# A change to a kernel

A Trainium2 kernel in raw Bass. Each change is traced through the code before it is run; then its result is given, and at the end why.

## The inputs

The reference program's inputs, by name, type and shape:

~~~text
x: float32 [4, 256, 256]
ctx_2048: float32 [4, 1601, 256]
pos_BxS2: int32 [4, 1601]
itok_BxS_4096_4607: int32 [4, 256]
mask_BxS2_bk0: bool [4, 1601]
L0_attn_qn_g: float32 [256]
L0_attn_qn_b: float32 [256]
L0_attn_kvn_g: float32 [256]
L0_attn_kvn_b: float32 [256]
L0_attn_Wq: float32 [256, 256]
L0_attn_bq: float32 [256]
L0_attn_Wkv: float32 [256, 512]
L0_attn_bkv: float32 [512]
L0_attn_Wo: float32 [256, 256]
L0_attn_bo: float32 [256]
L0_attn_ln_g: float32 [16]
L0_attn_ln_b: float32 [16]
L0_ffn_w_fc: float32 [1024, 256]
L0_ffn_w_proj: float32 [256, 1024]
L1_attn_norm_scale: float32 [256]
L1_attn_conv_w: float32 [256, 1, 4]
L1_attn_conv_b: float32 [256]
L1_attn_in_proj_w: float32 [768, 256]
L1_attn_dt_bias: float32 [256]
L1_attn_head_mix: float32 [16, 16]
L1_attn_out_proj_w: float32 [256, 256]
L1_xattn_Wq: float32 [2048, 256]
L1_xattn_Wk: float32 [512, 256]
L1_xattn_Wv: float32 [512, 256]
L1_xattn_Wo: float32 [256, 2048]
L1_xattn_q_norm_w: float32 [128]
L1_xattn_k_norm_w: float32 [128]
L1_ffn_w_gate: float32 [256, 8]
L1_ffn_wi_0: float32 [8, 256, 128]
L1_ffn_wi_1: float32 [8, 256, 128]
L1_ffn_wo: float32 [8, 128, 256]
~~~

## The kernel

This version passes the check below. Parts that the changes do not touch are left out, as marked.

~~~python
import math
from contextlib import ExitStack
import numpy as np
import concourse.bass as bass
from concourse import mybir
ALU = mybir.AluOpType
ACT = mybir.ActivationFunctionType
F32 = mybir.dt.float32
BF16 = mybir.dt.bfloat16
F16 = mybir.dt.float16
I32 = mybir.dt.int32
U32 = mybir.dt.uint32
U8 = mybir.dt.uint8
AX_X = mybir.AxisListType.X
P = 128
BATCH, SEQ, DM = 4, 256, 256
QT = SEQ // P
TILES = BATCH * QT
TOK = BATCH * SEQ
DC = DM // P
# ... lines 21 to 23 left out
FF = 4 * DM
FC = FF // P
MASKED = -1.0e30
class Stage:
    def __init__(self, nc, name):
        self.nc, self.name, self.ctx, self.numbers = nc, name, ExitStack(), []
    def __enter__(self):
        self.ctx.__enter__()
        return self
    def __exit__(self, *a):
        if self.numbers and a[0] is None:
            self.rewind()
        return self.ctx.__exit__(*a)
    def sb(self, name, shape, dt=F32):
        return self.ctx.enter_context(self.nc.sbuf_tensor(f"{self.name}_{name}", shape, dt))
    def banks(self):
        return self.ctx.enter_context(self.nc.psum_tensor(f"{self.name}_banks", [P, 8, 512], F32))
    def sem(self, name):
        s = self.ctx.enter_context(self.nc.semaphore(f"{self.name}_{name}"))
        self.numbers.append(s.num)
        return s
    def rewind(self):
        numbers, runs = sorted(self.numbers), []
        for n in numbers:
            if runs and runs[-1][1] == n:
                runs[-1][1] = n + 1
            else:
                runs.append([n, n + 1])
        for first, end in runs:
            self.nc.all_engine_barrier(sems_to_clear=range(first, end))
def chain(engine, sem):
    done = [0]
    def link(ins):
        done[0] += 1
        ins.then_inc(sem, 1)
        engine.wait_ge(sem, done[0])
# ... lines 60 to 62 left out
        last = nc.vector.bn_aggr(mean_var[:, t, :], stats[:, t, :])
# ... lines 64 to 68 left out
def self_attention(nc, x, const, w):
    with Stage(nc, "self") as st:
        sb, sem = st.sb, st.sem
        ps = st.banks()
        PAD = 32
        GROUPS = HEADS // 4
        UNITS_SELF = BATCH * GROUPS
        WIDE = P + SEQ
        ident, ident_b, half_pi = const["ident"], const["ident_b"], const["half_pi"]
# ... lines 78 to 86 left out
        causal = sb("causal", [P, SEQ])
        ones = sb("ones", [P, PAD + HD0])
# ... lines 89 to 91 left out
        size = sb("size", [P, 3, TILES])
# ... lines 93 to 107 left out
        sm = sb("sm", [P, 3, 4, WIDE])
        mx = sb("mx", [P, 4, QT, 4])
        inv = sb("inv", [P, P])
        p_t = sb("p_t", [P, 2, 4 * WIDE])
# ... lines 112 to 117 stand in the diff
        qkv_ready, qk_taken, v_taken, one_ready = sem("qkv_ready"), sem("qk_taken"), sem("v_taken"), sem("one_ready")
        rot_ready, squared, hvar_ready, hrs_done, hinv_ready = sem("rot_ready"), sem("squared"), sem("hvar_ready"), sem("hrs_done"), sem("hinv_ready")
# ... lines 120 to 124 left out
        with nc.Block() as block:
            @block.sync
            def _(sp):
                sp.dma_start(x[:], w["x"].rearrange("b (t p) d -> p (b t) d", p=P)).then_inc(x_loaded, 16)
                sp.dma_start(ident[:], w["ident"]).then_inc(x_loaded, 16)
                for dst, src in (
# ... lines 131 to 140 left out
                    (wave[:, 0], w["cos"]),
                    (wave[:, 1], w["sin"]),
                ):
# ... lines 144 to 149 stand in the diff
                        sp.dma_start(ln_cols[PAD * j:PAD * j + HD0, n:n + 1], w[col].rearrange("(d o) -> d o", o=1)).then_inc(cols_loaded, 16)
                for j in range(4):
# ... lines 152 to 155 left out
            def _(gp):
# ... lines 157 to 159 left out
                gp.wait_ge(loaded, 16 * 12)
# ... lines 161 to 169 left out
                for u in range(UNITS_SELF):
                    for t in range(QT):
                        part = sm[:, u % 3, :, t * P:t * P + (t + 1) * P]
                        gp.wait_ge(mx_ready, QT * u + t + 1)
                        nc.gpsimd.tensor_tensor(part, part, bcast(mx[:, u % 4, t, :], 2, (t + 1) * P), ALU.subtract).then_inc(lowered, 1)
            @block.vector
            def _(ve):
                link = chain(ve, dve_step)
                nc.vector.memset(half_pi[:], math.pi / 2)
# ... lines 179 to 184 stand in the diff
                for t in range(TILES):
                    last = nc.vector.bn_stats(stats[:, t, :], x[:, t, :])
# ... lines 187 to 189 left out
                link(nc.vector.tensor_scalar(size[:, 0, :], mean_var[:, :, 1], 1e-5, None, ALU.add))
                link(nc.vector.reciprocal(size[:, 0, :], size[:, 0, :]))
                link(nc.vector.tensor_tensor(size[:, 1, :], size[:, 0, :], mean_var[:, :, 1], ALU.mult))
                nc.vector.tensor_scalar(size[:, 1, :], size[:, 1, :], float(DM) * float(HD0) ** -0.5, None, ALU.mult).then_inc(size_ready, 1)
                ve.wait_ge(rs_done, 1)
                link(nc.vector.reciprocal(rs[:, 2, :], rs[:, 1, :]))
                for t in range(TILES):
                    nc.vector.tensor_scalar(xn[:, t, :], x[:, t, :], mean_var[:, t, 0:1], rs[:, 2, t:t + 1],
                                            ALU.subtract, ALU.mult).then_inc(xn_ready, 1)
                nc.vector.tensor_copy(ident_b[:], ident[:]).then_inc(ident_ready, 1)
                ve.wait_ge(loaded, 16 * 12)
# ... lines 201 to 206 left out
                def wave_of(t, n):
                    if n == 0:
                        ve.wait_ge(turn_ready, t + 1)
                        ve.wait_ge(qkv_ready, t + 1)
# ... lines 211 to 227 left out
                def invert(t):
# ... lines 229 to 231 left out
                    nc.vector.reciprocal(hinv[:, t % 2, :], hstat[:, t % 2, 3, :]).then_inc(hinv_ready, 1)
                for t in range(TILES):
# ... lines 234 to 236 left out
                    wave_of(t, 1).then_inc(qk_taken, 1)
                    ve.wait_ge(qk_taken, t + 1)
# ... lines 239 to 244 stand in the diff
                        ve.wait_ge(probs_t, u - 2)
                    for t in range(QT):
                        span = slice(t * P, t * P + (t + 1) * P)
                        for i in range(4):
                            last = nc.vector.tensor_tensor_reduce(sm[:, u % 3, i, span], ps[:, 4 + i, span], causal[:, SEQ - (t + 1) * P:SEQ],
# ... lines 250 to 275 left out
            def _(ac):
# ... lines 277 to 279 left out
                nc.scalar.activation(size[:, 2, :], size[:, 1, :], ACT.Sqrt).then_inc(size_done, 1)
                ac.wait_ge(size_done, 1)
                ac.wait_ge(loaded, 16 * 12)
# ... lines 283 to 298 left out
                def copy_turned(t):
# ... lines 300 to 303 left out
                    for n, turned in enumerate((q_t, k_t)):
                        last = nc.scalar.activation(turned[:, :, t * P:(t + 1) * P], bank[:, n], ACT.Identity, bias=ln_cols[:, 1:2],
                                                    scale=ln_cols[:, 0:1])
                    last.then_inc(qkt_ready, 1)
# ... lines 308 to 320 stand in the diff
                    flat = sm[:, u % 3].rearrange("p i n -> p (i n)")
                    nc.scalar.activation(flat, flat, ACT.Exp, scale=float(HD0) ** -0.5).then_inc(probs_ready, 1)
                def copy_pt(u):
# ... lines 324 to 326 left out
                    nc.scalar.copy(p_t[:, u % 2, :], ps[:, 0:3, :].rearrange("p a n -> p (a n)")).then_inc(pt_ready, 1)
# ... lines 328 to 333 left out
            def _(pe):
                for b in range(BATCH):
                    pe.wait_ge(xn_ready, 2 * b + 2)
                    for c in range(DC):
                        for q in range(QT):
                            last = nc.tensor.transpose(ps[:, b, c * SEQ + q * P:c * SEQ + (q + 1) * P],
                                                       xn[:, b * QT + q, c * P:(c + 1) * P], ident[:])
                    last.then_inc(xt_ready, 1)
                def project(t):
                    pe.wait_ge(qin_ready, t // QT + 1)
                    pe.wait_ge(kvin_ready, t // QT + 1)
                    if t >= 2:
# ... lines 346 to 351 stand in the diff
                        for c in range(DC):
                            nc.tensor.matmul(dst, src[:, c, tok], wt[:, c, :], start=(c == 0), stop=False)
                        last = nc.tensor.matmul(dst, one_row[:], bias, start=False, stop=True)
                    last.then_inc(qkv_ready, 1)
# ... lines 356 to 363 left out
                pe.wait_ge(loaded, 16 * 12)
# ... lines 365 to 436 left out
CTX_TILES = CTX_FULL + 1
# ... lines 438 to 440 left out
            "raw": st.sb("raw", [P, 1024]),
# ... lines 442 to 446 left out
def memory_attention(nc, x, const, a, w, kept):
    with Stage(nc, "memory") as st:
        sb, sem = st.sb, st.sem
        ps = st.banks()
        TURNS = 4
        raw_t = sb("raw_t", [P, 2, DC, CTX])
        raw = sb("raw", [P, 2, CTX_TILES, DM])
# ... lines 454 to 469 left out
        p_t = [sb(f"p_t_{part}", [P, 2, 4, P], BF16) for part in ("hi", "lo")]
# ... lines 471 to 505 left out
        with nc.Block() as block:
# ... lines 507 to 570 left out
            def _(ve):
# ... lines 572 to 579 left out
                def lower_rows(b):
                    ve.wait_ge(xnt_hi, b + 1)
                    tok = slice(b * SEQ, (b + 1) * SEQ)
                    nc.vector.tensor_tensor(xn_t[1][:, :, tok], ps[:, 4 + b, :].rearrange("p (c n) -> p c n", c=DC), xn_t[0][:, :, tok],
                                            ALU.subtract).then_inc(xnt_lo, 1)
# ... lines 585 to 601 left out
                def rest(t, g):
# ... lines 603 to 605 left out
                    nc.vector.tensor_tensor(p_t[1][rows, n % 2, some, :], part, p_t[0][rows, n % 2, some, :], ALU.subtract).then_inc(pt_lo, 1)
# ... lines 607 to 616 left out
                def piece_rest(i):
                    ve.wait_ge(piece_hi, i + 1)
                    nc.vector.tensor_tensor(piece_part(i, 1), piece_raw(i), piece_part(i, 0), ALU.subtract).then_inc(piece_lo, 1)
# ... lines 620 to 645 left out
            def _(ac):
# ... lines 647 to 653 left out
                def plain_high(b):
# ... lines 655 to 657 left out
                    nc.scalar.copy(ctx[0][:, b % 2], raw[:, b % 2]).then_inc(plain_hi, 1)
                def exponent(t):
# ... lines 660 to 662 left out
                    nc.scalar.activation(probs[:, t % 2, :], masked[:], ACT.Exp, bias=shift[:, t:t + 1], scale=SCALE,
                                         accum_out=sums[:, t:t + 1]).then_inc(probs_ready, 1)
                def high(t, g):
# ... lines 666 to 670 left out
                    nc.scalar.copy(p_t[0][rows, n % 2, some, :], part).then_inc(pt_hi, 1)
# ... lines 672 to 678 left out
                def high_rows(b):
                    ac.wait_ge(xt_ready, b + 1)
                    nc.scalar.copy(xn_t[0][:, :, b * SEQ:(b + 1) * SEQ], ps[:, 4 + b, :].rearrange("p (c n) -> p c n", c=DC)).then_inc(xnt_hi, 1)
# ... lines 682 to 764 left out
def ternary_ffn(nc, x, const, a):
    with Stage(nc, "ffn") as st:
        sb, sem = st.sb, st.sem
# ... lines 768 to 781 stand in the diff
        rs = sb("rs", [P, 2, TILES])
        half = sb("half", [P, TILES])
        rows = sb("rows", [P, TILES, DM])
        top = sb("top", [P, 2, TILES])
        rows_hi = sb("rows_hi", [P, DC, TOK], F16)
        rows_lo = sb("rows_lo", [P, DC, TOK], F16)
        h = sb("h", [P, 2, FF])
        off = sb("off", [P, 3, FF])
        squares = sb("squares", [P, 2, FF], BF16)
# ... lines 791 to 793 left out
        hvar = sb("hvar", [P, 2, TILES])
        htop = sb("htop", [P, 2, TILES])
# ... lines 796 to 805 stand in the diff
        h_clipped, h_t, hhi_ready, hlo_ready = sem("h_clipped"), sem("h_t"), sem("hhi_ready"), sem("hlo_ready")
        down_ready, added = sem("down_ready"), sem("added")
# ... lines 808 to 815 stand in the diff
                nc.gpsimd.memset(ones[:], 1.0).then_inc(ones_ready, 1)
                gp.wait_ge(ones_ready, 1)
                def centre(t):
                    gp.wait_ge(h_ready, t + 1)
                    nc.gpsimd.tensor_scalar(hmean[:, t:t + 1], hsum[:, t:t + 1], -1.0 / FF, None, ALU.mult).then_inc(mean_ready, 1)
                def deviate(t):
                    gp.wait_ge(hvar_ready, t + 1)
                    nc.gpsimd.tensor_tensor(hvar[:, 1, t:t + 1], hvar[:, 0, t:t + 1], half[:, 0:1], ALU.pow).then_inc(hvar_done, 1)
# ... lines 824 to 829 left out
            def _(ve):
                link = chain(ve, dve_step)
                row_means(nc, link, stats, mean_var)
                nc.vector.tensor_scalar(rs[:, 0, :], mean_var[:, :, 1], 1.0 + 1e-6, 1e-6 * 1e-5, ALU.mult, ALU.add).then_inc(rs_ready, 1)
                ve.wait_ge(rs_done, 1)
                link(nc.vector.reciprocal(rs[:, 1, :], rs[:, 1, :]))
                for s in range(2):
                    tiles = range(HALF_TILES * s, HALF_TILES * (s + 1))
                    some = slice(tiles.start, tiles.stop)
                    for t in tiles:
                        last = nc.vector.tensor_scalar(rows[:, t, :], x[:, t, :], mean_var[:, t, 0:1], rs[:, 1, t:t + 1],
                                                       ALU.subtract, ALU.mult)
                    link(last)
                    link(nc.vector.tensor_reduce(top[:, 0, some], rows[:, some, :], AX_X, ALU.max, apply_absolute_value=True))
                    link(nc.vector.reciprocal(top[:, 1, some], top[:, 0, some]))
                    link(nc.vector.tensor_scalar(top[:, 1, some], top[:, 1, some], 128.0, None, ALU.mult))
                    for t in tiles:
# ... lines 847 to 872 stand in the diff
                    link(nc.vector.tensor_reduce(htop[:, 0, t:t + 1], part, AX_X, ALU.max, apply_absolute_value=True))
                    link(nc.vector.reciprocal(htop[:, 1, t:t + 1], htop[:, 0, t:t + 1]))
                    link(nc.vector.tensor_scalar(htop[:, 1, t:t + 1], htop[:, 1, t:t + 1], 128.0, None, ALU.mult))
                    link(nc.vector.tensor_scalar(part, part, htop[:, 1, t:t + 1], CLIP, ALU.mult, ALU.min))
                    nc.vector.tensor_scalar(part, part, -CLIP, None, ALU.max).then_inc(h_clipped, 1)
                def vary(t):
                    ve.wait_ge(squared, t + 1)
                    nc.vector.tensor_scalar(hvar[:, 0, t:t + 1], hsq[:, t:t + 1], 1.0 / FF, 1e-6, ALU.mult, ALU.add).then_inc(hvar_ready, 1)
                def h_rest(t):
                    ve.wait_ge(hhi_ready, t + 1)
                    nc.vector.tensor_tensor(h_lo[:, t % 2], ps[:, 4:6, :].rearrange("p a (c n) -> p (a c) n", n=P),
# ... lines 884 to 890 stand in the diff
                                                   ALU.mult, ALU.add).then_inc(added, 1)
                    ve.wait_ge(added, t + 1)
                    nc.vector.bn_stats(stats[:, t, :], x[:, t, :])
                quantise(0)
                vary(0)
                for t in range(TILES):
                    if t + 1 < TILES:
                        quantise(t + 1)
# ... lines 899 to 904 left out
            @block.scalar
# ... lines 906 to 921 stand in the diff
                    nc.scalar.activation(h[:, t % 2, :], ps[:, 2 * (t % 2):2 * (t % 2) + 2, :].rearrange("p a n -> p (a n)"), ACT.Gelu,
                                         scale=up_size[:, t:t + 1], accum_out=hsum[:, t:t + 1]).then_inc(h_ready, 1)
                def centre(t):
                    ac.wait_ge(mean_ready, t + 1)
                    if t >= 3:
                        ac.wait_ge(h_t, t - 2)
                    nc.scalar.activation(off[:, t % 3, :], h[:, t % 2, :], ACT.Identity, bias=hmean[:, t:t + 1]).then_inc(off_ready, 1)
                def square(t):
                    if t >= 2:
                        ac.wait_ge(squared, t - 1)
                    nc.scalar.activation(squares[:, t % 2, :], h[:, t % 2, :], ACT.Square, bias=hmean[:, t:t + 1],
                                         accum_out=hsq[:, t:t + 1]).then_inc(squared, 1)
                def high(t):
                    ac.wait_ge(h_t, t + 1)
                    if t >= 2:
                        ac.wait_ge(down_ready, t - 1)
                    nc.scalar.copy(h_hi[:, t % 2], ps[:, 4:6, :].rearrange("p a (c n) -> p (a c) n", n=P)).then_inc(hhi_ready, 1)
                for t in range(2):
                    gelu(t)
                    centre(t)
                    square(t)
                for t in range(TILES):
                    if t + 2 < TILES:
                        gelu(t + 2)
                        centre(t + 2)
                    high(t)
                    if t + 2 < TILES:
                        square(t + 2)
            @block.tensor
            def _(pe):
                pe.wait_ge(ones_ready, 1)
                for b in range(BATCH):
                    pe.wait_ge(rows_ready, b // QT + 1)
                    for c in range(DC):
                        for q in range(QT):
# ... lines 957 to 965 stand in the diff
                    tok = slice(t * P, (t + 1) * P)
                    for n in range(2):
                        for k, (part, c) in enumerate((part, c) for part in (rows_hi, rows_lo) for c in range(DC)):
                            last = nc.tensor.matmul(ps[:, 2 * (t % 2) + n, :], part[:, c, tok], tern[0][:, c, n * 512:(n + 1) * 512],
                                                    start=(k == 0), stop=(k == 3))
                    last.then_inc(up_ready, 1)
                def turn(t):
                    pe.wait_ge(h_clipped, t + 1)
                    if t >= 1:
                        pe.wait_ge(hlo_ready, t)
                    for c in range(FC):
                        last = nc.tensor.transpose(ps[:, 4 + c // 4, c % 4 * P:(c % 4 + 1) * P],
                                                   off[:, t % 3, c * P:(c + 1) * P], const["ident"][:])
                    last.then_inc(h_t, 1)
                def down(t):
# ... lines 981 to 984 left out
                    for k, (part, c) in enumerate((part, c) for part in (h_hi, h_lo) for c in range(FC)):
# ... lines 986 to 997 stand in the diff
                    if t == 1:
                        pe.wait_ge(proj_ready, 1)
                    if t >= 1:
                        down(t - 1)
                    if t + 3 < TILES:
                        up(t + 3)
                down(TILES - 1)
def gated_scan(nc, x, const, a, w, kept, first_row):
    with Stage(nc, "scan") as st:
        sb, sem = st.sb, st.sem
        ps = st.banks()
# ... lines 1009 to 1021 left out
        cos, sin = sb("cos", [P, SEQ]), sb("sin", [P, SEQ])
# ... lines 1023 to 1043 left out
        loaded = sem("weights_loaded")
        dve_step, rs_ready, rs_done, masks_ready = sem("dve_step"), sem("rs_ready"), sem("rs_done"), sem("masks_ready")
        xr_ready, xt_ready, scaled, conv_done, xs_ready = sem("xr_ready"), sem("xt_ready"), sem("scaled"), sem("conv_done"), sem("xs_ready")
        swap_ready, proj_ready, dt_in, dt_exp, dt_ln, act_step = sem("swap_ready"), sem("proj_ready"), sem("dt_in"), sem("dt_exp"), sem("dt_ln"), sem("act_step")
# ... lines 1048 to 1065 left out
        with nc.Block() as block:
            @block.sync
            def _(sp):
# ... lines 1069 to 1074 left out
                ):
                    sp.dma_start(dst, src).then_inc(loaded, 16)
                sp.dma_start(ctx_t[:], a["ctx_t"][0].rearrange("(c p) n -> p c n", p=P)).then_inc(ctx_loaded, 16)
            @block.gpsimd
            def _(gp):
# ... lines 1080 to 1087 left out
                gp.wait_ge(loaded, 160)
# ... lines 1089 to 1110 left out
            def _(ve):
# ... lines 1112 to 1117 left out
                for t in range(TILES):
                    nc.vector.tensor_scalar(xr[:, t, :], x[:, t, :], mean_var[:, t, 0:1], rs[:, 1, t:t + 1],
                                            ALU.subtract, ALU.mult).then_inc(xr_ready, 1)
                ve.wait_ge(loaded, 160)
# ... lines 1122 to 1139 left out
                for t in range(TILES):
                    nc.vector.tensor_scalar(xn[:, t, :], x[:, t, :], mean_var[:, t, 0:1], rs[:, 3, t:t + 1],
                                            ALU.subtract, ALU.mult).then_inc(xn_ready, 1)
                def wait_projected(c, name):
                    ve.wait_ge(proj_ready, PROJECTED.index((c, name)) + 1)
# ... lines 1145 to 1147 left out
                def take_v(c):
                    wait_projected(c, "v")
                    nc.vector.tensor_tensor(by_row(v_in[:, c, :]), by_row(projected(c, "v")), bcast(cos[:], 1, BATCH), ALU.mult).then_inc(v_taken, 1)
# ... lines 1151 to 1155 left out
                def fall(c):
# ... lines 1157 to 1160 left out
                    nc.vector.tensor_tensor(chunks(since[:, c, :]), chunks(decay[:, c, :]),
                                            chunks(decay[:, c, :])[:, :, 0:1].to_broadcast([P, RUNS, CHUNK]),
                                            ALU.subtract).then_inc(since_ready, 1)
# ... lines 1164 to 1214 left out
            def _(ac):
# ... lines 1216 to 1222 left out
                for b in range(BATCH):
                    ac.wait_ge(xt_ready, b + 1)
                    for c in range(DC):
                        last = nc.scalar.activation(conv_in[:, c, b, TAPS - 1:], ps[:, b, c * SEQ:(c + 1) * SEQ], ACT.Identity,
                                                    scale=norm_scale[:, c:c + 1])
# ... lines 1228 to 1309 left out
QH, KVH, HD = 16, 4, 128
REP = QH // KVH
# ... lines 1312 to 1359 left out
        first, second, third, last = (5, 7, 10, 12) if g < GROUPS else (3, 4, 6, 7)
# ... lines 1361 to 1383 left out
    return engine.activation(cos, turns, ACT.Sin, scale=-1.0, bias=half_pi)
def cross_attention(nc, x, const, a, w, kept, first_row, experts):
    with Stage(nc, "cross") as keep:
        sb = keep.sb
        w_q, w_kv, k_gain, q_gain, freq = (kept[n] for n in ("w_q", "w_kv", "k_gain", "q_gain", "freq"))
        where, where_f, angle, sin = (kept[n] for n in ("where", "where_f", "angle", "sin"))
        ctx_t, in_t, k_tab, q_tab = (first_row[n] for n in ("ctx_t", "in_t", "k_tab", "q_tab"))
        w_o = [sb(f"w_o_{part}", [P, QH, DM], BF16) for part in ("hi", "lo")]
        ones = sb("ones", [P, 1])
# ... lines 1393 to 1397 left out
        cos = angle
# ... lines 1399 to 1404 left out
            loaded, dve_step, rs_ready, rs_done, row_ready = (st.sem(s) for s in ("loaded", "dve_step", "rs_ready", "rs_done", "row_ready"))
# ... lines 1406 to 1449 left out
def cross_stream(nc, x, const, a, w, experts, w_q, w_kv, w_o, k_gain, q_gain, freq, ones, own, half, own_t, in_t, ctx_t,
                 where, where_f, angle, turns, sin, k_tab, q_tab):
    with Stage(nc, "stream") as st:
        sb, sem = st.sb, st.sem
        ps = st.banks()
        cos = angle
# ... lines 1456 to 1469 left out
        top = sb("top", [P, REP * QT])
        shift = sb("shift", [P, REP * QT], BF16)
        flat = sb("flat", [8, P], BF16)
# ... lines 1473 to 1484 left out
        turned, hi_ready, lo_ready = sem("turned"), sem("hi_ready"), sem("lo_ready")
# ... lines 1486 to 1550 left out
        with nc.Block() as block:
# ... lines 1552 to 1620 left out
                        last = nc.tensor.transpose(ps[:, 6, h * P:(h + 1) * P], normed[:, h, :], const["ident"][:])
# ... lines 1622 to 1717 left out
                def square(u, n):
                    ac.wait_ge(projected, part_at[(u, n)] + 1)
                    if part_at[(u, n)] >= 1:
                        ac.wait_ge(squared, part_at[(u, n)])
                    if u >= 2:
                        ac.wait_ge(var_ready, u - 1)
                    heads, some = projected_heads(u, n), part_tiles(u, n)
                    for h in range(some.start, some.stop):
                        last = nc.scalar.activation(squares[:, h, :], heads[:, h - some.start, :], ACT.Square, accum_out=ss[:, u % 2, h:h + 1])
                    last.then_inc(squared, 1)
# ... lines 1728 to 1853 left out
            def _(ve):
# ... lines 1855 to 1915 left out
                def add_out(g, n):
# ... lines 1917 to 1920 left out
                    for q in range(QT):
                        tok = QT * (g // KVH) + q
                        nc.vector.scalar_tensor_tensor(x[:, tok, :], ps[:, out_bank(g, n), q * DM:(q + 1) * DM], inv[:, QT * n + q:QT * n + q + 1],
                                                       x[:, tok, :], ALU.mult, ALU.add).then_inc(added, 1)
                    if g % KVH == KVH - 1 and n == REP - 1:
                        ve.wait_ge(added, QT * (done + 1))
                        for q in range(QT):
                            tok = QT * (g // KVH) + q
# ... lines 1929 to 1976 left out
def expert_ffn(nc, x, const, a, w, first_row):
    with Stage(nc, "moe") as st:
        sb, sem = st.sb, st.sem
        ps = st.banks()
# ... lines 1981 to 2016 left out
        with nc.Block() as block:
# ... lines 2018 to 2026 left out
            def _(gp):
                def pair_rest(p):
# ... lines 2029 to 2033 left out
                    nc.gpsimd.tensor_tensor(w_down[1][:, pair], raw_down[:, pair], w_down[0][:, pair], ALU.subtract).then_inc(pair_lo, 1)
                pair_rest(1)
                for j in range(2 * E):
# ... lines 2037 to 2039 left out
                    nc.gpsimd.tensor_tensor(inner_part[1][:, e % 2, n * 512:(n + 1) * 512], inner[:, n, :],
                                            inner_part[0][:, e % 2, n * 512:(n + 1) * 512], ALU.subtract).then_inc(inner_lo, 1)
# ... lines 2042 to 2044 left out
            def _(ve):
# ... lines 2046 to 2050 left out
                for t in range(TILES):
                    nc.vector.tensor_scalar(xn[:, t, :], x[:, t, :], mean_var[:, t, 0:1], rs[:, 1, t:t + 1],
                                            ALU.subtract, ALU.mult).then_inc(xn_ready, 1)
                for b in range(BATCH):
                    ve.wait_ge(xnt_ready, b + 1)
                    tok = slice(b * SEQ, (b + 1) * SEQ)
                    nc.vector.tensor_tensor(xn_part[1][:, :, tok], ps[:, b, :].rearrange("p (c n) -> p c n", c=DC), xn_part[0][:, :, tok],
                                            ALU.subtract).then_inc(xnt_lo, 1)
# ... lines 2059 to 2074 left out
                nc.vector.tensor_tensor(two[:, 0, :], best[:, :, 1], best[:, :, 0], ALU.subtract).then_inc(diff_ready, 1)
# ... lines 2076 to 2099 left out
            def _(ac):
# ... lines 2101 to 2108 left out
                for b in range(BATCH):
                    tok = slice(b * SEQ, (b + 1) * SEQ)
# ... lines 2111 to 2113 left out
                    nc.scalar.copy(xn_t[:, :, tok], turned).then_inc(xnt_ready, 1)
# ... lines 2115 to 2139 left out
            def _(pe):
# ... lines 2141 to 2148 left out
                def up(e):
                    if e % 2 == 0 and e >= 2:
                        pe.wait_ge(pair_lo, e // 2)
                    for n in range(2):
                        if e == 0:
                            pe.wait_ge(xnt_lo, 2 * n + 2)
                        else:
                            pe.wait_ge(inner_ready, 2 * e - 1 + n)
                        for i in range(2):
                            for k, (one, two, c) in enumerate(terms):
                                last = nc.tensor.matmul(ps[:, 2 * n + i, :], up_weights(one, i, e, c), xn_part[two][:, c, n * 512:(n + 1) * 512],
                                                        start=(k == 0), stop=(k == 3 * DC - 1))
                        last.then_inc(up_ready, 1)
# ... lines 2162 to 2168 left out
                for e in range(E):
# ... lines 2170 to 2174 left out
                    for t in range(TILES):
# ... lines 2176 to 2179 left out
                            last = nc.tensor.matmul(ps[:, 4 + t % 4, 0:DM], inner_part[one][:, e % 2, t * P:(t + 1) * P], down_weights(two, e),
                                                    start=(one == two), stop=(one == 1))
# ... lines 2182 to 2188 stand in the diff
def run_ffn(nc, x, const, a, layer):
    ternary_ffn(nc, x, const, a)
def run_scan(nc, x, const, a, layer, kept, first_row):
    gated_scan(nc, x, const, a, layer("L1_attn_"), kept, first_row)
def run_cross(nc, x, const, a, layer, kept, first_row):
    cross_attention(nc, x, const, a, layer("L1_xattn_"), kept, first_row, layer("L1_ffn_"))
def run_experts(nc, x, const, a, layer, first_row):
    expert_ffn(nc, x, const, a, layer("L1_ffn_"), first_row)
def first_pair(tile):
    flat = tile.rearrange("p c n -> p (c n)")
    ups = [flat[:, i * 512:(i + 1) * 512].rearrange("p (e c m) -> p e c m", e=2, c=DC) for i in range(2)]
    return ups, flat[:, 1024:1536].rearrange("p (e n) -> p e n", e=2)
def decoder(nc, a, out):
    with Stage(nc, "model") as st:
        x = st.sb("x", [P, TILES, DM])
        ident = st.sb("ident", [P, P])
        ident_b = st.sb("ident_b", [P, P], BF16)
        half_pi = st.sb("half_pi", [P, 1])
        stats = st.sb("stats", [P, TILES, 6])
        const = {"ident": ident, "ident_b": ident_b, "half_pi": half_pi, "stats": stats}
# ... lines 2209 to 2219 stand in the diff
                             "k_tab": [row0.sb(f"k_tab_{f}", [P, KT, HD]) for f in ("cos", "sin")],
                             "q_tab": [row0.sb(f"q_tab_{f}", [P, QT, HD]) for f in ("cos", "sin")]}
                run_scan(nc, x, const, a, layer, kept, first_row)
                run_cross(nc, x, const, a, layer, kept, first_row)
                run_experts(nc, x, const, a, layer, first_row)
# ... lines 2225 to 2229 left out
def constants():
# ... lines 2231 to 2242 left out
    causal = np.zeros((P, SEQ), np.float32)
# ... lines 2244 to 2289 left out
~~~

## The check

Each version is built for the chip and then run in the instruction-level simulator with its race detector on. The run must end, and the outputs must be finite and agree with the reference within bounds. A version can fail by a data race, a semaphore race, a deadlock, NaN or inf, wrong values, a read of memory that it has not written, or a refusal by the build. The simulator fills memory that was never written with NaN and refuses most reads of bytes that still belong to an earlier tile.

## Change 1, to the kernel above

~~~diff
--- before.py
+++ after.py
@@ -112,6 +112,12 @@
         att = sb("att", [P, GROUPS, BATCH * P])
         x_loaded, loaded, late_loaded, out_loaded = sem("x_loaded"), sem("weights_loaded"), sem("causal_loaded"), sem("out_weights_loaded")
         bias_added, zeroed, ident_ready = sem("bias_added"), sem("zeroed"), sem("ident_ready")
+        raw_fc = sm[:].rearrange("p u i n -> p (u i n)")[:, 0:DC * FF]
+        below = p_t[:].rearrange("p u n -> p (u n)")[:, 0:DC * FF]
+        all_ones = sb("all_ones", [P, P])
+        fc_size = sb("fc_size", [P, 1])
+        fc_per = sb("fc_per", [P, 1])
+        fc_loaded, fc_summed, fc_spread = sem("fc_loaded"), sem("fc_summed"), sem("fc_spread")
         dve_step, rs_ready, rs_done = sem("dve_step"), sem("rs_ready"), sem("rs_done")
         size_ready, size_done, turn_ready = sem("size_ready"), sem("size_done"), sem("turn_ready")
         xn_ready, xt_ready, qin_ready, kvin_ready = sem("xn_ready"), sem("xt_ready"), sem("qin_ready"), sem("kvin_ready")
@@ -144,6 +150,7 @@
                     sp.dma_start(dst, src).then_inc(loaded, 16)
                 sp.dma_start(causal[:], w["causal"]).then_inc(late_loaded, 16)
                 sp.dma_start(b_o[:], w["bo"].partition_broadcast(P)).then_inc(late_loaded, 16)
+                sp.dma_start(raw_fc.rearrange("p (c n) -> p c n", c=DC), w["fc"].rearrange("(c p) n -> p c n", p=P)).then_inc(fc_loaded, 16)
                 sp.wait_ge(zeroed, 1)
                 for j in range(4):
                     for n, col in enumerate(("ln_g", "ln_b")):
@@ -179,6 +186,7 @@
                 nc.vector.memset(ones[:, 0:HD0], 0.0)
                 nc.vector.memset(ones[:, HD0:2 * HD0], 1.0)
                 nc.vector.memset(ones[:, 2 * HD0:], 0.0)
+                nc.vector.memset(all_ones[:], 1.0)
                 nc.vector.memset(one_row[:], 1.0).then_inc(one_ready, 1)
                 nc.vector.memset(padded[:], 0.0)
                 ve.wait_ge(x_loaded, 32)
@@ -239,6 +247,13 @@
                     rotate(t)
                     vary(t)
                 invert(TILES - 1)
+                ve.wait_ge(fc_spread, 1)
+                link(nc.vector.tensor_scalar(fc_per[:], const["fc_mean"][:], 1e-6, None, ALU.add))
+                link(nc.vector.reciprocal(fc_per[:], fc_per[:]))
+                tern_fc = const["tern_fc"][:].rearrange("p c n -> p (c n)")
+                nc.vector.tensor_scalar(below, raw_fc, fc_per[:, 0:1], -0.5, ALU.mult, ALU.is_lt)
+                link(nc.vector.tensor_scalar(tern_fc, raw_fc, fc_per[:, 0:1], 0.5, ALU.mult, ALU.is_gt))
+                nc.vector.tensor_tensor(tern_fc, tern_fc, below, ALU.subtract)
                 def mask(u):
                     ve.wait_ge(scores_ready, u + 1)
                     if u >= 3:
@@ -308,13 +323,22 @@
                 def take_values(t):
                     ac.wait_ge(qkv_ready, t + 1)
                     nc.scalar.copy(v[:, HD0 + t * HEADS * PAD:HD0 + (t + 1) * HEADS * PAD].rearrange("p (h d) -> p h d", h=HEADS)[:, :, 0:HD0], ps[:, 6 + t % 2, 0:DM].rearrange("p (h d) -> p h d", h=HEADS)).then_inc(v_taken, 1)
+                def spread_size():
+                    ac.wait_ge(qkv_ready, 5)
+                    nc.scalar.activation(const["fc_mean"][:], ps[:, 6, DM:DM + 1], ACT.Identity, scale=1.0 / (FF * DM)).then_inc(fc_spread, 1)
                 ac.wait_ge(zeroed, 2)
                 take_values(0)
                 deviate(0)
                 for t in range(TILES):
+                    if t + 1 == 4:
+                        spread_size()
                     if t + 1 < TILES:
                         take_values(t + 1)
                         deviate(t + 1)
+                    if t == 0:
+                        ac.wait_ge(fc_loaded, 16)
+                        nc.scalar.activation(below, raw_fc, ACT.Abs,
+                                             accum_out=fc_size[:]).then_inc(fc_summed, 1)
                     copy_turned(t)
                 def exponent(u):
                     ac.wait_ge(lowered, QT * (u + 1))
@@ -346,6 +370,9 @@
                         pe.wait_ge(qk_taken, t - 1)
                         pe.wait_ge(v_taken, t - 1)
                     tok = slice(t * P, (t + 1) * P)
+                    if t == 4:
+                        pe.wait_ge(fc_summed, 1)
+                        nc.tensor.matmul(ps[:, 6, DM:DM + 1], all_ones[:], fc_size[:], start=True, stop=True)
                     for dst, src, wt, bias in ((ps[:, 4 + t % 2, 0:DM], qin_t, w_qk[:, :, 0:DM], b_qk[0:1, 0:DM]),
                                                (ps[:, 4 + t % 2, DM:2 * DM], kvin_t, w_qk[:, :, DM:2 * DM], b_qk[0:1, DM:2 * DM]),
                                                (ps[:, 6 + t % 2, 0:DM], kvin_t, w_v, b_v[0:1, :])):
@@ -768,14 +795,14 @@
         ps = st.banks()
         CLIP = 128.0 - 1e-6
         HALF_TILES = TILES // 2
-        raw = [sb("raw_fc", [P, DC * FF]), sb("raw_proj", [P, FC * DM])]
-        tern = [sb("tern_fc", [P, DC, FF], F16), sb("tern_proj", [P, FC, DM], F16)]
-        below = sb("below", [P, 2, DC * FF], F16)
-        sized = sb("sized", [P, 2, DC * FF], F16)
+        raw = sb("raw_proj", [P, FC * DM])
+        tern = [const["tern_fc"], sb("tern_proj", [P, FC, DM], F16)]
+        below = sb("below", [P, FC * DM], F16)
+        sized = sb("sized", [P, FC * DM], F16)
         ones = sb("ones", [P, P])
-        size = sb("size", [P, 2])
-        mean_size = sb("mean_size", [P, 2])
-        per_size = sb("per_size", [P, 2])
+        size = sb("size", [P, 1])
+        mean_size = sb("mean_size", [P, 1])
+        per_size = sb("per_size", [P, 1])
         up_size = sb("up_size", [P, TILES])
         stats = const["stats"]
         mean_var = sb("mean_var", [P, TILES, 2])
@@ -796,10 +823,10 @@
         down_size = sb("down_size", [P, TILES])
         h_hi = sb("h_hi", [P, 2, FC, P], F16)
         h_lo = sb("h_lo", [P, 2, FC, P], F16)
-        loaded = [sem("fc_loaded"), sem("proj_loaded")]
+        loaded = sem("proj_loaded")
         dve_step, rs_ready, rs_done = sem("dve_step"), sem("rs_ready"), sem("rs_done")
-        ones_ready, sizes_ready, size_spread, sizes_known = sem("ones_ready"), sem("sizes_ready"), sem("size_spread"), sem("sizes_known")
-        fc_ready, proj_ready = sem("fc_ready"), sem("proj_ready")
+        ones_ready, sizes_ready, size_spread, sizes_known, up_sized = sem("ones_ready"), sem("sizes_ready"), sem("size_spread"), sem("sizes_known"), sem("up_sized")
+        proj_ready = sem("proj_ready")
         rows_ready, rows_t, hi_ready, lo_ready = sem("rows_ready"), sem("rows_t"), sem("hi_ready"), sem("lo_ready")
         up_ready, h_ready, mean_ready, off_ready = sem("up_ready"), sem("h_ready"), sem("mean_ready"), sem("off_ready")
         squared, hvar_ready, hvar_done = sem("squared"), sem("hvar_ready"), sem("hvar_done")
@@ -808,8 +835,7 @@
         with nc.Block() as block:
             @block.sync
             def _(sp):
-                sp.dma_start(raw[0][:].rearrange("p (c n) -> p c n", c=DC), a["L0_ffn_w_fc"].rearrange("(c p) n -> p c n", p=P)).then_inc(loaded[0], 16)
-                sp.dma_start(raw[1][:].rearrange("p (c n) -> p c n", c=FC), a["L0_ffn_w_proj"].rearrange("(c p) n -> p c n", p=P)).then_inc(loaded[1], 16)
+                sp.dma_start(raw[:].rearrange("p (c n) -> p c n", c=FC), a["L0_ffn_w_proj"].rearrange("(c p) n -> p c n", p=P)).then_inc(loaded, 16)
             @block.gpsimd
             def _(gp):
                 nc.gpsimd.memset(half[:], -0.5)
@@ -847,26 +873,22 @@
                         last = nc.vector.tensor_scalar(rows[:, t, :], rows[:, t, :], top[:, 1, t:t + 1], CLIP, ALU.mult, ALU.min)
                     link(last)
                     nc.vector.tensor_scalar(rows[:, some, :], rows[:, some, :], -CLIP, None, ALU.max).then_inc(rows_ready, 1)
-                ve.wait_ge(size_spread, 1)
-                link(nc.vector.tensor_scalar(mean_size[:], ps[:, 0, 0:2], 1.0 / (FF * DM), None, ALU.mult))
-                link(nc.vector.tensor_scalar(per_size[:], mean_size[:], 1e-6, None, ALU.add))
-                nc.vector.reciprocal(per_size[:], per_size[:]).then_inc(sizes_known, 1)
-                ve.wait_ge(sizes_known, 1)
-                nc.vector.tensor_scalar(up_size[:], top[:, 0, :], mean_size[:, 0:1], 1.0 / 128.0, ALU.mult, ALU.mult)
-                nc.vector.tensor_scalar(mean_size[:, 1:2], mean_size[:, 1:2], 1.0 / 128.0, None, ALU.mult)
-                def ternary(i):
-                    flat = tern[i][:].rearrange("p c n -> p (c n)")
-                    nc.vector.tensor_scalar(below[:, i], raw[i][:], per_size[:, i:i + 1], -0.5, ALU.mult, ALU.is_lt)
-                    link(nc.vector.tensor_scalar(flat, raw[i][:], per_size[:, i:i + 1], 0.5, ALU.mult, ALU.is_gt))
-                    return nc.vector.tensor_tensor(flat, flat, below[:, i], ALU.subtract)
-                ternary(0).then_inc(fc_ready, 1)
-                ve.wait_ge(fc_ready, 1)
+                nc.vector.tensor_scalar(up_size[:], top[:, 0, :], const["fc_mean"][:, 0:1], 1.0 / 128.0, ALU.mult, ALU.mult).then_inc(up_sized, 1)
                 for b in range(BATCH):
                     ve.wait_ge(hi_ready, b + 1)
                     tok = slice(b * SEQ, (b + 1) * SEQ)
                     nc.vector.tensor_tensor(rows_lo[:, :, tok], ps[:, 4 + b, :].rearrange("p (c n) -> p c n", c=DC),
                                             rows_hi[:, :, tok], ALU.subtract).then_inc(lo_ready, 1)
-                ternary(1).then_inc(proj_ready, 1)
+                ve.wait_ge(size_spread, 1)
+                link(nc.vector.tensor_scalar(mean_size[:], ps[:, 6, 0:1], 1.0 / (FF * DM), None, ALU.mult))
+                link(nc.vector.tensor_scalar(per_size[:], mean_size[:], 1e-6, None, ALU.add))
+                link(nc.vector.reciprocal(per_size[:], per_size[:]))
+                nc.vector.tensor_scalar(mean_size[:], mean_size[:], 1.0 / 128.0, None, ALU.mult).then_inc(sizes_known, 1)
+                ve.wait_ge(sizes_known, 1)
+                flat = tern[1][:].rearrange("p c n -> p (c n)")
+                nc.vector.tensor_scalar(below[:], raw[:], per_size[:, 0:1], -0.5, ALU.mult, ALU.is_lt)
+                link(nc.vector.tensor_scalar(flat, raw[:], per_size[:, 0:1], 0.5, ALU.mult, ALU.is_gt))
+                nc.vector.tensor_tensor(flat, flat, below[:], ALU.subtract).then_inc(proj_ready, 1)
                 def quantise(t):
                     part = off[:, t % 3, :]
                     ve.wait_ge(off_ready, t + 1)
@@ -884,7 +906,7 @@
                                             h_hi[:, t % 2], ALU.subtract).then_inc(hlo_ready, 1)
                 def add(t):
                     ve.wait_ge(hvar_done, t + 1)
-                    link(nc.vector.tensor_scalar(down_size[:, t:t + 1], htop[:, 0, t:t + 1], hvar[:, 1, t:t + 1], mean_size[:, 1:2],
+                    link(nc.vector.tensor_scalar(down_size[:, t:t + 1], htop[:, 0, t:t + 1], hvar[:, 1, t:t + 1], mean_size[:, 0:1],
                                                  ALU.mult, ALU.mult))
                     ve.wait_ge(down_ready, t + 1)
                     nc.vector.scalar_tensor_tensor(x[:, t, :], ps[:, 6 + t % 2, 0:DM], down_size[:, t:t + 1], x[:, t, :],
@@ -906,16 +928,16 @@
             def _(ac):
                 ac.wait_ge(rs_ready, 1)
                 nc.scalar.activation(rs[:, 1, :], rs[:, 0, :], ACT.Sqrt).then_inc(rs_done, 1)
-                for i in range(2):
-                    ac.wait_ge(loaded[i], 16)
-                    last = nc.scalar.activation(sized[:, i, :], raw[i][:], ACT.Abs, accum_out=size[:, i:i + 1])
-                last.then_inc(sizes_ready, 1)
+                ac.wait_ge(loaded, 16)
+                nc.scalar.activation(sized[:], raw[:], ACT.Abs, accum_out=size[:]).then_inc(sizes_ready, 1)
                 for b in range(BATCH):
                     ac.wait_ge(rows_t, b + 1)
                     nc.scalar.copy(rows_hi[:, :, b * SEQ:(b + 1) * SEQ],
                                    ps[:, 4 + b, :].rearrange("p (c n) -> p c n", c=DC)).then_inc(hi_ready, 1)
                 def gelu(t):
                     ac.wait_ge(up_ready, t + 1)
+                    if t == 0:
+                        ac.wait_ge(up_sized, 1)
                     if t >= 2:
                         ac.wait_ge(squared, t - 1)
                         ac.wait_ge(off_ready, t - 1)
@@ -957,9 +979,6 @@
                             last = nc.tensor.transpose(ps[:, 4 + b, c * SEQ + q * P:c * SEQ + (q + 1) * P],
                                                        rows[:, b * QT + q, c * P:(c + 1) * P], const["ident"][:])
                     last.then_inc(rows_t, 1)
-                    if b == 0:
-                        pe.wait_ge(sizes_ready, 1)
-                        nc.tensor.matmul(ps[:, 0, 0:2], ones[:], size[:], start=True, stop=True).then_inc(size_spread, 1)
                 def up(t):
                     if t >= 2:
                         pe.wait_ge(h_ready, t - 1)
@@ -986,12 +1005,12 @@
                         last = nc.tensor.matmul(ps[:, 6 + t % 2, 0:DM], part[:, t % 2, c, :], tern[1][:, c, :],
                                                 start=(k == 0), stop=(k == 2 * FC - 1))
                     last.then_inc(down_ready, 1)
-                pe.wait_ge(fc_ready, 1)
+                pe.wait_ge(sizes_ready, 1)
+                nc.tensor.matmul(ps[:, 6, 0:1], ones[:], size[:], start=True, stop=True).then_inc(size_spread, 1)
                 pe.wait_ge(lo_ready, 1)
                 up(0)
+                up(1)
                 pe.wait_ge(lo_ready, 2)
-                up(1)
-                pe.wait_ge(lo_ready, BATCH)
                 up(2)
                 for t in range(TILES):
                     turn(t)
@@ -2182,7 +2201,7 @@
                         last.then_inc(down_ready, 1)
 def run_self(nc, x, const, a, layer):
     w = layer("L0_attn_")
-    w.update(cos=a["c_self_cos"], sin=a["c_self_sin"], causal=a["c_self_causal"], x=a["x"], ident=a["c_ident"])
+    w.update(cos=a["c_self_cos"], sin=a["c_self_sin"], causal=a["c_self_causal"], fc=a["L0_ffn_w_fc"], x=a["x"], ident=a["c_ident"])
     self_attention(nc, x, const, w)
 def run_memory(nc, x, const, a, layer, kept):
     memory_attention(nc, x, const, a, layer("L1_xattn_"), kept)
@@ -2209,11 +2228,13 @@
         x_stored = st.sem("x_stored")
         def layer(prefix):
             return {k[len(prefix):]: v for k, v in a.items() if k.startswith(prefix)}
-        run_self(nc, x, const, a, layer)
         with Stage(nc, "early") as early:
             kept = early_tiles(early)
-            run_memory(nc, x, const, a, layer, kept)
-            run_ffn(nc, x, const, a, layer)
+            with Stage(nc, "tern") as tern:
+                const["tern_fc"], const["fc_mean"] = tern.sb("fc", [P, DC, FF], F16), tern.sb("fc_mean", [P, 1])
+                run_self(nc, x, const, a, layer)
+                run_memory(nc, x, const, a, layer, kept)
+                run_ffn(nc, x, const, a, layer)
             with Stage(nc, "row0") as row0:
                 first_row = {"ctx_t": row0.sb("ctx_t", [P, DC, CTX]),
                              "in_t": [row0.sb(f"in_t_{part}", [P, DC, CTX_TILES * P], BF16) for part in ("hi", "lo")],
~~~

### Trace

1. Hunks in order.
- Self tiles: `raw_fc` is the first 2048 fp32 columns of `sm`, `below` the first 2048 of `p_t`. New are `all_ones`, `fc_size`, `fc_per` and three semaphores.
- Self sync: one DMA fills `raw_fc`, `fc_loaded` +16.
- Self vector: memset of `all_ones`, then a ternary block before `mask`.
- Self scalar: `spread_size` and an Abs pass with `accum_out`.
- Self tensor: a matmul into `ps[:, 6, DM:DM+1]` at t == 4.
- Ffn tiles: fc buffers go, and the size tiles shrink to one column.
- Ffn semaphores: `fc_ready` goes, `up_sized` comes, `loaded` becomes single.
- Ffn sync: one load.
- Ffn vector: `up_size` from `fc_mean`; proj sizing and ternary after the `lo_ready` loop.
- Ffn `add`: column 0 of `mean_size`.
- Ffn scalar: one Abs pass; `gelu(0)` waits `up_sized`.
- Ffn tensor: the size matmul leaves the b == 0 trip and bank 0, and now stands after all transposes, into bank 6 column 0. `up(1)` moves ahead of `lo_ready` 2, and the wait for `BATCH` goes.
- Decoder: stages `early` and `tern` now enclose self attention; `fc` is passed in.

2. Overlay sizes. `sm` has 3*4*384 = 4608 columns and `p_t` has 2*1536 = 3072, so 2048 fits both. Does `raw_fc` outlive its bytes? Units 0 and 1 of `sm` cover 0..3071. Their first printed writer is `mask(u)` on the vector engine, after `link(... raw_fc ... ALU.is_gt)` has waited for its own completion. The other reader of `raw_fc` precedes that instruction on the same FIFO queue. Closed for the printed writers; tile definitions 93 to 107 are left out.

3. `below`. The scalar engine writes it during Abs, and the vector engine rewrites it after `ve.wait_ge(fc_spread, 1)`, an increment that comes later on the scalar queue. The final `tensor_tensor` reads it. `copy_pt(0)` would overwrite `p_t`, but it consumes unit 0, whose probabilities come through `mx_ready` and `lowered` from vector work behind that `tensor_tensor`. Ordered. The operands are fp32 and F16 in SBUF, legal for elementwise work.

4. Self matmul at t == 4. The values group of t = 4 uses bank 6, columns 0..255, while the new output is column 256. `pe.wait_ge(v_taken, t - 1)` is 3, so `take_values(2)` has released the bank. The new group is complete (start and stop) before the values group starts, so the bit clearing that the Trainium skill's PSUM page describes harms no open sum. The read waits `qkv_ready` 5. `project(6)` waits `v_taken` 5, which follows `spread_size` on the scalar queue. `all_ones` is set before the vector instructions that raise `xn_ready`, and the tensor engine waits for those. Ordered.

5. Can that wait deadlock? `project(4)` needs `fc_summed`, raised in scalar trip t = 0 after `take_values(1)` and `deviate(1)`. Those depend on earlier projections and on a DMA issued before `sp.wait_ge(zeroed, 1)`. `spread_size` waits for exactly what `take_values(4)` waits for next. No cycle appears.

6. `fc_per` is linked twice before use, and `fc_mean` is written before `fc_spread`. The last write of `tern_fc` ends before the later stages, since `mask(0)` and its successors follow it on the same queue and the stage ends in a barrier.

7. Space. During self attention the `early` tiles and 4096 + 4 bytes are newly live. The self and early totals cannot be formed from the printed lines, so this remains a modest doubt.

8. Ffn, bank 6. The transposes write `ps[:, 4 + b, ...]`: b = 0 bank 4, b = 1 bank 5, b = 2 bank 6, b = 3 bank 7. Bank 6 column 0 belongs to c = 0, q = 0 of b = 2. Its readers are the scalar `nc.scalar.copy(rows_hi[...], ps[:, 4 + b, :]...)` after `rows_t` 3, and the vector `tensor_tensor(rows_lo..., ps[:, 4 + b, :]...)` after `hi_ready` 3. The new writer is
`pe.wait_ge(sizes_ready, 1)`
`nc.tensor.matmul(ps[:, 6, 0:1], ones[:], size[:], start=True, stop=True)`.
What orders it after those two reads?

9. The only wait directly ahead of it is `sizes_ready` 1, raised by the Abs activation, which stands before the four `rows_hi` copies on the scalar queue. It says nothing about them. The earlier tensor waits are `ones_ready` and `rows_ready` 1 and 2, all raised before the transposed data is read. `pe.wait_ge(lo_ready, 1)` comes after the matmul and would cover only bank 4.

10. By hand: the tensor queue issues b = 0, 1, 2, 3, and `rows_t` reaches 4. The proj load and Abs pass may have finished long before, so `sizes_ready` is 1. The matmul follows at once, while the scalar engine may be copying bank 4. The bank 6 copy still lies ahead, and the vector read further still. All 128 partitions of column 0 then hold the size sum in place of the first column of the transposed tile. If Abs is late, the copies only begin after it, and the matmul is released at the same moment. Thus the bank 6 reads have no ordering edge with the write on any schedule.

11. Could the vector side protect it? `ve.wait_ge(size_spread, 1)` orders only the vector read of the sum and the vector work behind it after the write. The vector engine reads bank 6 for b = 2 before that wait, with nothing between that read and the tensor write. The former text used bank 0, which no transpose touches. The same pair also puts two engines on one bank and quadrant at once, which the Trainium skill's PSUM page names a collision.

12. Remaining ffn places. `up(0)` and `up(1)` use tokens 0..255, covered by `lo_ready` 1; `up(2)` and `up(3)` use 256..511, covered by 2. `up(4)` runs at t = 1 after `proj_ready`, which follows all four `lo_ready` increments. `turn(0)` writes banks 4 and 5 after `h_clipped` 1, also behind the vector loop. `gelu(0)` waits `up_sized`, and later `gelu` trips inherit it on that queue. `mean_size` is scaled only after `per_size` has been linked. These hold.

13. Weighing. The ffn matmul into bank 6 is unordered against a scalar read and a vector read of the same column, certain on every schedule. Wrong values would follow, but a race detector should report the conflict first. Space is only a doubt. The forecast is a data race in `ternary_ffn` on PSUM bank 6.

Verdict before the run: it fails with a data race (chance of passing: 4 in 100).

### Result

The version failed with a data race.

~~~text
PsumBankConflict: PSUM bank conflict (core 0): Activation READ(ffn_banks) and the earlier PE WRITE(ffn_banks) both use PSUM bank 6, partitions 0-31, and nothing orders them: the earlier instruction is PE instruction #1530 and engine Activation is only synchronized with PE instructions through #1525.
Prior Instruction I-3572 :  PE Matmult wait:S[ffn_sizes_ready]>=1 out=[dt.float32@ffn_banks_set+3072:[[4096, 128], [1, 1]]] in=[dt.float32@ffn_size_set:[[1, 128], [1, 1]], dt.float32@ffn_ones_set:[[128, 128], [1, 128]]] start_tensor_calc=True stop_tensor_calc=True tile_size=(128, 128) tile_position=(0, 0)  update:S[ffn_size_spread]++1
Current Instruction I-3459 : ACT TensorCopy wait:S[ffn_rows_t]>=3 out=[dt.float16@ffn_rows_hi_set+512:[[2048, 128], [1024, 2], [1, 256]]] in=[dt.float32@ffn_banks_set+3072:[[4096, 128], [1, 512]]]  update:S[ffn_hi_ready]++1
~~~

## Trying a fix

Steps 8 to 10 found this fault. The current read, I-3459, is the bank 6 `rows_hi` copy behind `rows_t` 3; the prior write, I-3572, is the `sizes_ready` matmul, PE #1530, while Activation is synchronized only through #1525. Waiting for `lo_ready` 3 covers both readers.

~~~diff
--- before.py
+++ after.py
@@ -1006,10 +1006,10 @@
                                                 start=(k == 0), stop=(k == 2 * FC - 1))
                     last.then_inc(down_ready, 1)
-                pe.wait_ge(sizes_ready, 1)
-                nc.tensor.matmul(ps[:, 6, 0:1], ones[:], size[:], start=True, stop=True).then_inc(size_spread, 1)
                 pe.wait_ge(lo_ready, 1)
                 up(0)
                 up(1)
-                pe.wait_ge(lo_ready, 2)
+                pe.wait_ge(lo_ready, 3)
+                pe.wait_ge(sizes_ready, 1)
+                nc.tensor.matmul(ps[:, 6, 0:1], ones[:], size[:], start=True, stop=True).then_inc(size_spread, 1)
                 up(2)
                 for t in range(TILES):
~~~

`lo_ready` 3 follows the vector read of bank 6, which itself waits for the scalar copy through `hi_ready` 3, so the matmul comes after both. All `lo_ready` increments precede the vector wait for `size_spread`, and `up(0)` and `up(1)` use banks 0 to 3, so no cycle appears. `down(0)` stays behind the sum's reader through `proj_ready`. The tile sizes do not change. A later fault hidden by this stop, or one in left-out lines, is the remaining risk. Chance of passing: 91 in 100.

The patched version passed the check.

The run confirms that with `pe.wait_ge(lo_ready, 3)` ahead of the matmul the simulator finds no fault; the patched version was not run on a chip. The patch cures the fault. The size sum now follows `up(0)` and `up(1)`, which no longer wait for `sizes_ready` directly. `up(2)` stood behind `sizes_ready` already, but it now waits for `lo_ready` 3 where `lo_ready` 2 covered its rows. A bank from 0 to 3 with its own ordering was another place to mend. The rest of the change is kept.

## Why change 1 failed

The deciding rule is in the message and in the Trainium skill's PSUM page: two engines on one bank and quadrant need an order. That page reports measured error 1004 and wrong data when the accesses overlap. Before the change the sum used bank 0, and `up(0)`, its next writer, stood behind `fc_ready`, which followed the vector read of the sum.

The trace in hindsight. The forecast was right, by the reported pair; steps 8 to 10 decided it. Step 2 is false in "The other reader of `raw_fc` precedes that instruction on the same FIFO queue": there are two other readers, and the Abs pass is on the scalar queue. `ve.wait_ge(fc_spread, 1)` orders it. Step 7 is false in "4096 + 4 bytes are newly live": `all_ones`, `fc_size` and `fc_per` add 512 + 4 + 4, so 4620 beside the early tiles. The space doubt is settled, since the build gave a program that ran. Steps 2 and 7 leaned on left-out tile definitions. Step 11's vector read of bank 6 is the same fault's second pair, not named by the message; the patched version orders it by the same wait.

To carry over. When a matmul result moves to another PSUM bank or to another place on the tensor queue, list every access that another engine makes to the quadrants of that bank that the matmul writes. Check that each is ordered with the matmul, directly or through other waits. An increment raised by earlier work on the reading engine does not cover a later read, and a read of the previous contents of the columns that the matmul writes must come before the matmul.
